# A change to a kernel

A Trainium2 kernel in raw Bass. Each change is traced through the code before it is run; then its result is given, and at the end why.

## The inputs

From the reference program:

~~~python
kernel_name = 'mk_macaron_d1_jaxref_r4_77d11f'
_drawn_inputs = setup_inputs
def setup_inputs(seed: int=0):
    np.random.seed(seed)
    _w = jnp.asarray
    def _L0_attn_setup():
        import jax, jax.numpy as jnp
        import numpy as np
        D_MODEL = 512
        N_HEAD = 16
        HEAD_DIM = D_MODEL // N_HEAD
        SCALE = 1.0 / HEAD_DIM ** 0.5
        key = jax.random.key(seed)
        kx, kq, kk, kv, ko = jax.random.split(key, 5)
        std = 1.0 / np.sqrt(D_MODEL)
        return {'x': jax.random.normal(kx, (2, 512, D_MODEL), dtype=jnp.float32), 'w_q': jax.random.normal(kq, (D_MODEL, D_MODEL), dtype=jnp.float32) * std, 'w_k': jax.random.normal(kk, (D_MODEL, D_MODEL), dtype=jnp.float32) * std, 'w_v': jax.random.normal(kv, (D_MODEL, D_MODEL), dtype=jnp.float32) * std, 'w_o': jax.random.normal(ko, (D_MODEL, D_MODEL), dtype=jnp.float32) * std}
    _L0_attn_in = _L0_attn_setup()
    def _L0_ffn_setup():
        import jax, jax.numpy as jnp
        import numpy as np
        @jax.custom_vjp
        def ste_sign(x):
            return jnp.sign(x)
        def _ste_fwd(x):
            return (jnp.sign(x), None)
        def _ste_bwd(_, g):
            return (g,)
        ste_sign.defvjp(_ste_fwd, _ste_bwd)
        D_MODEL = 512
        D_HIDDEN = 2048
        key = jax.random.key(seed)
        k_x, k_up, k_dn = jax.random.split(key, 3)
        x = jax.random.normal(k_x, (2, 512, D_MODEL), dtype=jnp.float32)
        up_weight = jax.random.normal(k_up, (D_HIDDEN, D_MODEL), dtype=jnp.float32) * 0.02
        down_weight = jax.random.normal(k_dn, (D_MODEL, D_HIDDEN), dtype=jnp.float32) * 0.02
        up_scale = jnp.ones((D_HIDDEN,), dtype=jnp.float32)
        down_scale = jnp.ones((D_MODEL,), dtype=jnp.float32)
        output_scale = jnp.ones((1,), dtype=jnp.float32)
        return {'x': x, 'up_weight': up_weight, 'down_weight': down_weight, 'up_scale': up_scale, 'down_scale': down_scale, 'output_scale': output_scale}
    _L0_ffn_in = _L0_ffn_setup()
    _d = {'L0_attn_x': _L0_attn_in['x'], 'L0_attn_w_q': _L0_attn_in['w_q'], 'L0_attn_w_k': _L0_attn_in['w_k'], 'L0_attn_w_v': _L0_attn_in['w_v'], 'L0_attn_w_o': _L0_attn_in['w_o'], 'L0_ffn_up_weight': _L0_ffn_in['up_weight'], 'L0_ffn_down_weight': _L0_ffn_in['down_weight'], 'L0_ffn_up_scale': _L0_ffn_in['up_scale'], 'L0_ffn_down_scale': _L0_ffn_in['down_scale'], 'L0_ffn_output_scale': _L0_ffn_in['output_scale']}
    _x0 = _d['L0_attn_x']
    _d['L0_attn_x'] = jax.random.normal(jax.random.fold_in(jax.random.key(seed), 1), (2, 2048, 512), dtype=_x0.dtype)
    del _x0
    return _d
def setup_inputs(seed=0):
    import zlib
    import numpy as np
    out = dict(_drawn_inputs(seed))
    spreads = {'L0_ffn_up_scale': (1.0, 0.2), 'L0_ffn_down_scale': (1.0, 0.2)}
    factors = {'L0_attn_w_q': 8.0, 'L0_attn_w_k': 8.0, 'L0_attn_w_v': 8.0, 'L0_attn_w_o': 8.0}
    for name, (base, spread) in spreads.items():
        noise = np.random.default_rng([zlib.crc32(name.encode()), seed]).standard_normal(out[name].shape)
        drawn = base * np.exp(spread * noise) if base else spread * noise
        out[name] = jnp.asarray(drawn.astype(out[name].dtype))
    for name, factor in factors.items():
        out[name] = (out[name] * factor).astype(out[name].dtype)
    return out
~~~

## The kernel

This version passes the check below. Parts that the changes do not touch are left out, as marked.

~~~python
import concourse.bass as bass
from concourse import mybir
from contextlib import ExitStack
F32 = mybir.dt.float32
F32R = mybir.dt.float32r
ALU = mybir.AluOpType
ACT = mybir.ActivationFunctionType
AX = mybir.AxisListType
P = 128
BATCH, SEQ, D, HID = 2, 2048, 512, 2048
TOK = BATCH * SEQ
HEADS, HD = 16, 32
SCALE = 1.0 / HD ** 0.5
EPS = 1e-5
CH = 512
NCH = TOK // CH
DT = D // P
HT = HID // P
KT = SEQ // P
QC = SEQ // CH
NH = BATCH * HEADS
# ... lines 22 to 24 left out
WO_AT, BIG_AT = 0, 16
# ... lines 26 to 30 left out
def f32(ap):
    return ap.bitcast(F32)
def flat(ap):
    return ap.rearrange("p a b -> p (a b)")
def chunk(ap, n):
    return ap[:, :, n * CH:(n + 1) * CH]
class Chip:
    def __init__(self, nc, ctx):
        self.nc, self.ctx = nc, ctx
        self.bank = [ctx.enter_context(nc.psum_tensor(f"bank{i}", [P, CH], F32)) for i in range(8)]
    def sb(self, name, at, shape, dt=F32):
        return self.nc.alloc_sbuf_tensor_at(name, shape, dt, offset=BASE + int(at * KIB))
    def sem(self, name):
        return self.ctx.enter_context(self.nc.semaphore(name))
# ... lines 45 to 48 left out
class Norm:
    def __init__(self, c, ones_mean):
# ... lines 51 to 57 left out
        self.dve, self.act, self.pe = c.sem("norm_dve"), c.sem("norm_act"), c.sem("norm_pe")
        self.first, self.first_squared = c.sem("norm_first"), c.sem("norm_first_squared")
# ... lines 60 to 92 left out
    def split_centred(self, dve, i, N, lo, hi):
        h = HALF[i]
        dve.wait_ge(self.act, N * NA + 1 + i)
        self.nc.vector.tensor_tensor(lo[:, h, :], self.cent[:, h, :], f32(hi[:, h, :]), ALU.subtract).then_inc(self.dve, 1)
# ... lines 97 to 110 left out
    def invert(self, dve, i, N, done, more=0):
# ... lines 112 to 138 left out
    def vector_first(self, dve, st):
        nc, x, work = self.nc, st.x[0], self.work
        for h, loaded in ((0, st.first_half), (1, st.loaded[0])):
            dve.wait_ge(loaded, 16)
            nc.vector.tensor_tensor(work[:, h, :], x[:, 2 * h, :], x[:, 2 * h + 1, :], ALU.add).then_inc(self.first, 1)
        dve.wait_ge(self.first, 2)
        nc.vector.tensor_tensor(self.sum[:], work[:, 0, :], work[:, 1, :], ALU.add).then_inc(self.dve, 2)
# ... lines 146 to 149 left out
        for h in range(2):
            nc.vector.tensor_tensor(self.cent[:, HALF[h], :], x[:, HALF[h], :], mean, ALU.subtract).then_inc(self.first, 1)
# ... lines 152 to 155 left out
    def vector_first_squares(self, dve):
        work = self.work
        for h in range(2):
            dve.wait_ge(self.first_squared, h + 1)
            self.nc.vector.tensor_tensor(work[:, 2 * h, :], work[:, 2 * h, :], work[:, 2 * h + 1, :], ALU.add).then_inc(self.first, 1)
        dve.wait_ge(self.first, 6)
        self.nc.vector.tensor_tensor(self.sum[:], work[:, 0, :], work[:, 2, :], ALU.add).then_inc(self.dve, 2)
# ... lines 163 to 194 left out
    def tensor(self, pe, k, N):
        nc = self.nc
        pe.wait_ge(self.dve, N * NV + (4, 11 if deferred(N) else 9)[k])
        out = (self.mean_ps, self.var_ps)[k]
        nc.tensor.matmul(out[:], self.ones[:], self.sum_hi[:], start=True, stop=False)
        nc.tensor.matmul(out[:], self.ones[:], self.sum_lo[:], start=False, stop=True).then_inc(self.pe, 1)
class Stream:
    def __init__(self, c, ones_mean):
# ... lines 203 to 207 left out
        self.norm = Norm(c, ones_mean)
        self.loaded = [c.sem(f"x_loaded{i}") for i in range(2)]
        self.stored, self.first_half = c.sem("x_stored"), c.sem("x_first_half")
# ... lines 211 to 214 left out
    def load_first(self, sp, src):
        for h, sem in ((0, self.first_half), (1, self.loaded[0])):
            sp.dma_start(self.x[0][:, HALF[h], :], chunk(src, 0)[:, HALF[h], :]).then_inc(sem, 16)
    def wait_loaded(self, eng, N):
        eng.wait_ge(self.loaded[N % 2], 16 * (N // 2 + 1))
    def wait_half(self, pe, N, h):
        pe.wait_ge(self.norm.dve, NV * N + (6 if deferred(N) else NV - 1) + h)
    def vector_norm(self, dve, k, N):
        self.norm.vector(dve, k, N, self.input(N)[:], self.lo[N % 2][:], self.hi[N % 2][:])
    def scalar_norm(self, act, k, N):
        self.norm.scalar(act, k, N, self.hi[N % 2][:])
class Signs:
    def __init__(self, c, tag, up_raw, down_raw, order, stages, stage_of):
# ... lines 228 to 232 left out
        self.loaded = [c.sem(f"{tag}_sign_loaded{i}") for i in range(len(stages))]
        self.made = [c.sem(f"{tag}_sign_made{q}") for q in range(len(order))]
        self.half, self.pool_half = c.sem(f"{tag}_sign_half"), c.sem(f"{tag}_sign_pool_half")
# ... lines 236 to 239 left out
    def wait_loaded(self, eng, q):
        eng.wait_ge(self.loaded[self.stage_of[q]], 16 * (len(self.before(q)) + 1))
# ... lines 242 to 251 left out
    def make(self, act, q):
        self.wait_loaded(act, q)
        self.nc.scalar.activation(self.piece(q), flat(self.stages[self.stage_of[q]][:]), ACT.Sign).then_inc(self.made[q], 1)
    def vector_make(self, dve, q, count):
# ... lines 256 to 259 left out
        self.nc.vector.scalar_tensor_tensor(self.piece(q), raw, 0.0, f32(self.piece(q)), ALU.is_gt, ALU.subtract).then_inc(self.made[q], 1)
    def pool_make(self, pool, q, count):
# ... lines 262 to 266 left out
        self.nc.gpsimd.tensor_tensor(self.piece(q), raw, f32(self.piece(q)), ALU.subtract).then_inc(self.made[q], 1)
class HeadOut:
    def __init__(self, c, att, sums_scr, inv_all):
        self.nc, self.att, self.sums_scr, self.inv_all = c.nc, att, sums_scr, inv_all
        self.raw, self.total = c.sb("head_raw", HEAD_AT, [P, CH]), c.sb("head_total", HEAD_AT + 2, [P, CH])
        self.tot_t, self.inv_t = c.sb("head_tot_t", HEAD_AT + 4.75, [P, KT]), c.sb("head_inv_t", HEAD_AT + 4.8125, [P, KT])
        self.out_copied, self.sums_copied = c.sem("head_out_copied"), c.sem("head_sums_copied")
        self.out_stored, self.sums_moved = c.sem("head_out_stored"), c.sem("head_sums_moved")
        self.inv_stored, self.divided = c.sem("head_inv_stored"), c.sem("head_divided")
    def copy_out(self, act, H, o_ps):
        if H > 0:
            act.wait_ge(self.out_stored, 16 * QC * H)
# ... lines 279 to 289 left out
    def move_sums(self, sp, H):
# ... lines 291 to 295 left out
        sp.dma_start(self.tot_t[:], self.sums_scr.rearrange("a (b c) -> (a b) c", c=KT)).then_inc(self.sums_moved, 16)
# ... lines 297 to 308 left out
class OProj:
    def __init__(self, c, st, att, wo, inv_all):
        self.nc, self.st, self.att, self.wo, self.inv_all = c.nc, st, att, wo, inv_all
# ... lines 312 to 315 left out
        self.loaded, self.scaled = c.sem("op_loaded"), c.sem("op_scaled")
        self.hi_done, self.lo_done = c.sem("op_hi_done"), c.sem("op_lo_done")
        self.ready, self.added = c.sem("op_ready"), c.sem("op_added")
# ... lines 319 to 329 left out
    def pool_scale(self, pool, m):
        pool.wait_ge(self.loaded, OP_LOADS * (m + 1))
        self.nc.gpsimd.tensor_tensor(flat(self.raw[:]), flat(self.raw[:]), flat(self.inv[m][:]), ALU.mult).then_inc(self.scaled, 1)
    def pool_split_lo(self, pool, m):
        pool.wait_ge(self.hi_done, m + 1)
        self.nc.gpsimd.tensor_tensor(flat(self.st.lo[m % 2][:]), flat(self.raw[:]), flat(f32(self.st.hi[m % 2][:])),
                                     ALU.subtract).then_inc(self.lo_done, 1)
    def scale(self, dve, m):
        dve.wait_ge(self.loaded, OP_LOADS * (m + 1))
        self.nc.vector.tensor_tensor(self.raw[:], self.raw[:], self.inv[m][:], ALU.mult).then_inc(self.scaled, 1)
    def split_hi(self, act, m):
        act.wait_ge(self.scaled, m + 1)
        self.nc.scalar.activation(self.st.hi[m % 2][:], self.raw[:], ACT.Copy).then_inc(self.hi_done, 1)
    def split_lo(self, dve, m):
        dve.wait_ge(self.hi_done, m + 1)
        self.nc.vector.tensor_tensor(self.st.lo[m % 2][:], self.raw[:], f32(self.st.hi[m % 2][:]),
                                     ALU.subtract).then_inc(self.lo_done, 1)
    def product(self, pe, m, t, steps=range(STEPS)):
# ... lines 348 to 358 left out
    def add(self, dve, m, t):
        dve.wait_ge(self.ready, DT * m + t + 1)
        x = self.st.x[m % 2][:, t, :]
        self.nc.vector.tensor_tensor(x, self.bank(t)[:], x, ALU.add).then_inc(self.added, 1)
RING, RAW, LAG = 4, 2, 3
class Ffn:
    def __init__(self, c, tag, N0, st, signs, x_out, vecs, oproj=None):
        self.nc, self.N0, self.st, self.signs, self.x_out, self.vecs, self.oproj = c.nc, N0, st, signs, x_out, vecs, oproj
# ... lines 367 to 371 left out
        self.up_ready, self.up_read = c.sem(f"{tag}_up_ready"), c.sem(f"{tag}_up_read")
        self.hid_ready, self.hid_used = c.sem(f"{tag}_hid_ready"), c.sem(f"{tag}_hid_used")
        self.scaled, self.out_done = c.sem(f"{tag}_scaled"), c.sem(f"{tag}_out_done")
        self.last_ready, self.last_out = c.sem(f"{tag}_last_ready"), c.sem(f"{tag}_last_out")
    def steps(self, n):
        if self.oproj is None and n == NCH - 1:
            return ({3: (0, 1), 4: (2, 3), 6: (4,), 8: (5, 6), 9: (7, 8), 11: (9,), 12: (10,), 13: (11, 12), 14: (13, 14, 15), 15: (16, 17)},
                    {6: (0,), 11: (1,), 14: (2, 3)}, {6: 0, 11: 1}, 2)
        if self.oproj is None and n == 0:
            return ({6: (0, 1), 7: (2, 3), 9: (4,), 10: (5, 6), 12: (7, 8), 13: (9, 10), 14: (11,), 15: (12, 13, 14, 15)},
                    {9: (0, 1), 11: (2,), 14: (3,)}, {9: 0, 14: 1}, 4)
        if self.oproj is None:
            return ({3: (0, 1), 4: (2, 3), 6: (4,), 8: (5, 6), 10: (7, 8), 11: (9, 10), 13: (11,), 14: (12,), 15: (13, 14, 15)},
                    {6: (0, 1), 8: (2,), 13: (3,)}, {6: 0, 13: 1}, 2)
        if n == 0:
            return ({8: (0, 1, 2, 3), 10: (4,), 11: (5, 6), 12: (7, 8, 9, 10), 14: (11,), 15: (12, 13, 14, 15)},
                    {10: (0, 1), 11: (2,), 14: (3,)}, {10: 0, 13: 1}, 4)
        if n == NCH - 2:
            return ({6: (0, 1, 2, 3), 8: (4,), 9: (5, 6, 7, 8), 10: (9,), 11: (10,), 12: (11, 12, 13), 13: (14, 15), 15: (16, 17)},
                    {8: (0,), 11: (1,), 13: (2, 3)}, {8: 0, 11: 1}, 2)
        return ({6: (0, 1, 2, 3), 8: (4,), 9: (5, 6), 10: (7, 8, 9, 10), 12: (11,), 13: (12,), 14: (13, 14, 15)},
                {8: (0, 1), 9: (2,), 12: (3,)}, {8: 0, 11: 1}, 2)
    def ahead(self, n):
        return self.oproj is None or n < NCH - 1
    def store(self, sp, n):
        sp.dma_start(chunk(self.x_out, n), self.st.out[:]).then_inc(self.st.stored, 16)
    def in_pieces(self, n):
        return self.oproj is not None and n == NCH - 1
    def store_pieces(self, sp, n):
        for dt in range(DT):
            sp.wait_ge(self.last_out, dt + 1)
            sp.dma_start(chunk(self.x_out, n)[:, dt, :], self.st.out[:, dt, :]).then_inc(self.st.stored, 16)
    def vector(self, dve, n, late={}, last_step=None):
        nc, st, N, oproj = self.nc, self.st, self.N0 + n, self.oproj
        dve_at, _, _, add_at = self.steps(n)
        for ht in range(HT):
# ... lines 408 to 410 left out
            nc.vector.tensor_tensor(self.hid_lo[:, ht % RING, :], self.hid[:, ht % RAW, :],
                                    f32(self.hid_hi[:, ht % RING, :]), ALU.subtract).then_inc(self.hid_ready, 1)
# ... lines 413 to 416 left out
            if self.ahead(n):
                if ht == (add_at if oproj else min(dve_at)):
                    st.wait_loaded(dve, N + 1)
                if oproj and add_at <= ht < add_at + DT:
                    oproj.add(dve, n + 1, ht - add_at)
                if oproj and ht == add_at + DT:
                    dve.wait_ge(oproj.added, DT * (n + 2))
                for k in dve_at.get(ht, ()):
                    st.vector_norm(dve, k, N + 1)
# ... lines 426 to 431 left out
        if N % NCH or self.oproj:
            dve.wait_ge(st.stored, 16 * (n + (NCH if self.oproj else 0)))
        x, down = st.x[N % 2], self.vecs["down"]
        if deferred(N):
            dve.wait_ge(st.norm.dve, NV * N + NV)
# ... lines 437 to 444 stand in the diff
                dve.wait_ge(self.last_ready, dt + 1)
            ins = nc.vector.scalar_tensor_tensor(st.out[:, dt, :], self.down_ps[dt][:], down[:, dt:dt + 1],
# ... lines 447 to 452 stand in the diff
        for ht in range(HT):
            act.wait_ge(self.up_ready, n * HT + ht + 1)
            if n * HT + ht >= RAW:
                act.wait_ge(self.hid_ready, n * HT + ht + 1 - RAW)
# ... lines 457 to 461 left out
            for step in late.get(ht, ()):
# ... lines 463 to 465 left out
            if self.ahead(n):
                for k in act_at.get(ht, ()):
# ... lines 468 to 470 left out
    def tensor(self, pe, n, free=None, early=None):
        nc, st, N, oproj, signs = self.nc, self.st, self.N0 + n, self.oproj, self.signs
        _, _, pe_at, add_at = self.steps(n)
        for ht in range(HT + LAG):
            if ht < HT:
                if n * HT + ht >= 2:
                    pe.wait_ge(self.up_read, n * HT + ht - 1)
                if n == 0 and ht % 4 == 0:
                    signs.wait_made(pe, ht // 4)
                for dt in range(DT):
                    if ht == 0 and dt % 2 == 0:
                        st.wait_half(pe, N, dt // 2)
                    for i, part in enumerate((st.hi, st.lo)):
                        ins = nc.tensor.matmul(self.up_ps[ht % 2][:], signs.up[:, ht // 4, dt, ht % 4 * P:(ht % 4 + 1) * P],
                                               part[N % 2][:, dt, :], start=(dt == 0 and i == 0),
                                               stop=(dt == DT - 1 and i == 1))
                ins.then_inc(self.up_ready, 1)
            if oproj and add_at <= ht < add_at + DT and self.ahead(n):
                oproj.product(pe, n + 1, ht - add_at)
            if ht == 1 and early:
                early(pe)
            if (n, ht) == (0, 2) and not oproj:
                st.norm.tensor(pe, 1, N)
            if ht in pe_at and not oproj and self.ahead(n):
                st.norm.tensor(pe, pe_at[ht], N + 1)
            h = ht - LAG
            if h >= 0:
                if h == 0 and n > 0:
                    pe.wait_ge(self.scaled, DT * n)
                if h == 0 and free:
                    free(pe)
                if n == 0 and h % 4 == 0:
                    signs.wait_made(pe, 4 + h // 4)
                pe.wait_ge(self.hid_ready, n * HT + h + 1)
                for dt in range(DT):
                    for i, part in enumerate((self.hid_hi, self.hid_lo)):
                        ins = nc.tensor.matmul(self.down_ps[dt][:], signs.down[:, h, dt * P:(dt + 1) * P],
                                               part[:, h % RING, :], start=(h == 0 and i == 0),
                                               stop=(h == HT - 1 and i == 1))
                    if h == HT - 1 and self.in_pieces(n):
                        ins.then_inc(self.last_ready, 1)
                if h < HT - 1 or not self.in_pieces(n):
                    ins.then_inc(self.hid_used, 1)
            if ht in pe_at and oproj and self.ahead(n):
                st.norm.tensor(pe, pe_at[ht], N + 1)
# ... lines 516 to 522 stand in the diff
        self.nc, self.st, self.w_st, self.qk_parts, self.v_scr, self.N0 = c.nc, st, w_st, qk_parts, v_scr, NCH
        self.w_hi, self.w_lo = c.sb("qkv_w_hi", BIG_AT, [P, 3, DT, D], F32R), c.sb("qkv_w_lo", BIG_AT + 24, [P, 3, DT, D], F32R)
        self.o_hi, self.o_lo = c.sb("qkv_o_hi", BIG_AT + 48, [P, QR, CH], F32R), c.sb("qkv_o_lo", BIG_AT + 56, [P, QR, CH], F32R)
# ... lines 526 to 537 stand in the diff
    def all_stored(self, eng, n):
        for s in range(QR):
            eng.wait_ge(self.stored[s], PER_O * n)
    def store(self, sp, n, t):
        s = t % QR
        if t < 8:
            sp.wait_ge(self.qk_read, 8 * n + t + 1)
            rows = slice((t % 4) * P, (t % 4 + 1) * P)
            for part, src in ((0, self.o_hi), (1, self.o_lo)):
                dst = self.qk_parts[t // 4][part][rows, n * CH:(n + 1) * CH]
                sp.dma_start(dst, f32(src[:, s, :])).then_inc(self.stored[s], 16)
        else:
            sp.wait_ge(self.v_read, 4 * n + t - 8 + 1)
            row = n * CH + (t - 8) * P
            sp.dma_start(self.v_scr[row:row + P, :], self.o_v[:, s, :]).then_inc(self.stored[s], 16)
    def slot_free(self, eng, n, t):
        if PER_O * n + BEFORE[t // 4] > 0:
            eng.wait_ge(self.stored[t % QR], PER_O * n + BEFORE[t // 4])
    def split_lo_weights(self, dve, i):
        w, cols = W_PARTS[i]
# ... lines 558 to 563 stand in the diff
        self.nc.scalar.activation(self.w_hi[:, w, :, cols], self.w_st[w][:, :, cols], ACT.Copy).then_inc(self.w_rounded, 1)
    def vector(self, dve, n, t):
        s = t % QR
        if t < 8:
            dve.wait_ge(self.act_read, n * 8 + t + 1)
# ... lines 569 to 575 stand in the diff
        act.wait_ge(self.out_ready, n * NT + t + 1)
        self.slot_free(act, n, t)
        if t < 8:
            self.nc.scalar.activation(self.o_hi[:, s, :], self.out_ps[s][:], ACT.Copy).then_inc(self.act_read, 1)
# ... lines 580 to 593 stand in the diff
            pe.wait_ge(self.v_read, 4 * (n - 1) + t + 1)
        for dt in range(DT):
            if t == 0 and dt % 2 == 0:
                st.wait_half(pe, N, dt // 2)
            for a, b in PARTS3:
                if which < 2:
                    left, right = w[a][:, which, dt, i * P:(i + 1) * P], parts[b][:, dt, :]
                else:
                    left, right = parts[b][:, dt, i * P:(i + 1) * P], w[a][:, which, dt, :]
                ins = self.nc.tensor.matmul(self.out_ps[t % QR][:], left, right,
                                            start=(dt == 0 and (a, b) == (0, 0)),
                                            stop=(dt == DT - 1 and (a, b) == (1, 0)))
# ... lines 606 to 627 stand in the diff
def all_joined(H):
# ... lines 629 to 635 stand in the diff
def pooled(H):
    return (0, 2, 4) if H == NH - 1 else tuple(range(0, KT, 2)) + ((KT - 1,) if H < NH - 2 else ())
def moved(H):
    return (1, 3, 5, 6, 7, 9, 10, 11) if H == NH - 1 else tuple(range(1, KT - 1, 2))
def in_place(H, kt):
    return kt in moved(H)[:CHAINS]
def direct(H):
    return tuple(kt for kt in range(KT) if kt not in pooled(H) and kt not in moved(H))
# ... lines 644 to 652 left out
class Attention:
    def __init__(self, c, qk_parts, v_scr, head_out, ident, ones_sum):
# ... lines 655 to 666 left out
        self.loaded = [c.sem(f"att_loaded{i}") for i in range(NB)]
        self.ones_set = c.sem("att_ones_set")
        self.m_ready, self.m_read = c.sem("att_m_ready"), c.sem("att_m_read")
        self.neg_dve, self.neg_pe, self.neg_loaded = c.sem("att_neg_dve"), c.sem("att_neg_pe"), c.sem("att_neg_loaded")
        self.s_ready, self.exp_done, self.p_used = c.sem("att_s_ready"), c.sem("att_exp_done"), c.sem("att_p_used")
        self.summed, self.dma_summed = c.sem("att_summed"), [c.sem(f"att_dma_summed{x}") for x in range(CHAINS)]
        self.chains_joined, self.sum_joined = c.sem("att_chains_joined"), c.sem("att_sum_joined")
        self.move_begun, self.t_ready = c.sem("att_move_begun"), c.sem("att_t_ready")
# ... lines 675 to 678 left out
    def turn_bank(self, H):
        return self.m_ps[m_bank(H, TURN_SLOT)]
    def load(self, sp, X):
        b, row, col = X % NB, X % HEADS * HD, X // HEADS * SEQ
        for which, st in ((0, self.q_st[b]), (1, self.k_st[b])):
            for i, part in enumerate(((0, 0, 1), (0, 1, 0))[which]):
                sp.dma_start(f32(st[i * HD:(i + 1) * HD, :]),
                             self.qk_parts[which][part][row:row + HD, col:col + SEQ]).then_inc(self.loaded[b], 16)
        sp.dma_start(self.v_st[b][:], self.v_scr[col:col + SEQ, row:row + HD].rearrange("(t p) d -> p t d", p=P)
                     ).then_inc(self.loaded[b], 16)
    def max_rows(self, sp, H):
        for r, rows in enumerate((self.neg_hi, self.neg_lo)):
            sp.wait_ge(self.neg_dve, NEG * H + 2 + r)
            sp.dma_start(f32(self.q_st[H % NB][KQ + r:KQ + r + 1, :].rearrange("o (t p) -> o t p", p=P)),
                         f32(rows[:])).then_inc(self.neg_loaded, 16)
    def head_free(self, sp, H):
        sp.wait_ge(self.s_ready, UNITS * H)
        sp.wait_ge(self.p_used, KT * H)
    def set_ones(self, b):
        self.nc.gpsimd.memset(f32(self.k_st[b][KQ:KM, :]), 1.0).then_inc(self.ones_set, 1)
    def add(self, pool, H, kt):
        i = pooled(H).index(kt)
        pool.wait_ge(self.exp_done, UNITS * H + QC * (kt + 1))
# ... lines 702 to 708 left out
        self.nc.gpsimd.tensor_tensor(self.acc[H % 2][:], a[:], self.prob[kt % PR][:], ALU.add).then_inc(self.summed, 1)
    def move(self, pool, H, kt):
        i = moved(H).index(kt)
        x = i % CHAINS
        pool.wait_ge(self.exp_done, UNITS * H + QC * (kt + 1))
        if i // CHAINS == 1:
            pool.wait_ge(self.p_used, KT * H + moved(H)[x] + 1)
# ... lines 716 to 718 left out
        self.nc.gpsimd.dma_start(self.dma_acc[H % 2][x][:], self.prob[kt % PR][:], accum_op=ALU.add).then_inc(self.dma_summed[x], 16)
    def join_chains(self, pool, H):
# ... lines 721 to 726 left out
        self.nc.gpsimd.dma_start(first[:], second[:], accum_op=ALU.add).then_inc(self.chains_joined, 16)
    def join_sum(self, pool, H):
# ... lines 729 to 733 left out
        self.nc.gpsimd.dma_start(self.dma_acc[H % 2][0][:], self.acc[H % 2][:], accum_op=ALU.add).then_inc(self.sum_joined, 16)
    def pool_tile(self, pool, H, kt):
        if kt in pooled(H) and kt != pooled(H)[0]:
            self.add(pool, H, kt)
        elif kt in moved(H) and not in_place(H, kt):
            self.move(pool, H, kt)
    def last_tile_taken(self, eng, q):
        H, kt = NH - 1, KT - PR + q
        eng.wait_ge(self.p_used, KT * H + kt + 1)
        if kt in moved(H):
# ... lines 744 to 749 left out
    def first_block(self, dve, n):
        self.reduce_block(dve, n, self.first_bank(n), n // UNITS, n % UNITS // QC, n % QC)
    def negate(self, dve, H):
# ... lines 753 to 755 left out
        self.nc.vector.tensor_reduce(self.neg_max[:], self.row_max[H % 2][:], axis=AX.X, op=ALU.max, negate=True).then_inc(self.neg_dve, 1)
    def rows_out(self, dve, H, t_ps):
# ... lines 758 to 760 left out
        self.nc.vector.tensor_copy(self.neg_hi[:], t_ps[0:KT, 0:P]).then_inc(self.neg_dve, 1)
        dve.wait_ge(self.neg_dve, NEG * H + 2)
        self.nc.vector.tensor_tensor(self.neg_lo[:], t_ps[0:KT, 0:P], f32(self.neg_hi[:]), ALU.subtract).then_inc(self.neg_dve, 1)
    def vector_tile(self, dve, H, kt):
        T = H + 1 + (kt + LEAD) // KT
        for q in range(QC):
# ... lines 767 to 775 stand in the diff
        if H == NH - 1 and kt == 12:
            self.head_out.invert(dve, H - 1)
    def tile_free(self, act, H, kt):
        if in_place(H, kt):
            if H >= 2:
# ... lines 781 to 783 left out
        if old < 0:
            old, h = old + KT, H - 1
# ... lines 786 to 789 left out
        act.wait_ge(self.p_used, KT * h + old + 1)
        if old in pooled(h):
            act.wait_ge(self.summed, adds_to(h, old))
        elif old in moved(h):
            act.wait_ge(self.dma_summed[moved(h).index(old) % CHAINS], 16 * moves_to(h, old))
    def scalar_tile(self, act, H, kt):
# ... lines 796 to 800 left out
        for q in range(QC):
            act.wait_ge(self.s_ready, UNITS * H + QC * kt + q + 1)
            self.nc.scalar.activation(into[:, q * CH:(q + 1) * CH], self.s_ps[(UNITS * H + kt * QC + q) % SR][:], ACT.Exp,
                                      scale=SCALE).then_inc(self.exp_done, 1)
            if q == 1 and H > 0 and kt == G:
                act.wait_ge(self.p_used, KT * H)
# ... lines 807 to 816 left out
    def first_maxima(self, pe, n):
# ... lines 818 to 824 left out
        if n == UNITS:
            pe.wait_ge(self.neg_dve, NEG)
        self.maxima(self.first_bank(n), T, n % UNITS // QC, n % QC)
    def transpose_max(self, pe, H, t_ps):
        pe.wait_ge(self.neg_dve, NEG * H + 1)
        self.nc.tensor.transpose(t_ps[0:KT, 0:P], self.neg_max[:], self.ident[:]).then_inc(self.neg_pe, 1)
    def out_tile(self, pe, H, kt):
        pe.wait_ge(self.exp_done, UNITS * H + QC * (kt + 1))
# ... lines 833 to 838 left out
        if kt in direct(H):
            if kt == direct(H)[0]:
                pe.wait_ge(self.m_read, UNITS * NH)
# ... lines 842 to 863 left out
    def bank_free(self, pe, H, at):
        old = at - MR
        if old == SUMS_SLOT and H == 0:
            old -= MR
        if old == SUMS_SLOT:
            pe.wait_ge(self.head_out.sums_copied, H)
        elif old == TURN_SLOT:
            pe.wait_ge(self.neg_dve, NEG * (H + 2))
        elif old < 0:
            pe.wait_ge(self.m_read, UNITS * (H + 1) + AHEAD + old + 1)
        else:
            pe.wait_ge(self.m_read, min(UNITS * (H + 1) + AHEAD + AT_SLOT[old] + 1, UNITS * NH))
    def tensor_group(self, pe, H, u, beside=None):
# ... lines 877 to 879 left out
        for kt in range(G * u, G * u + G):
            T = H + 1 + (kt + LEAD) // KT
            if kt == KT - LEAD and T < NH:
                pe.wait_ge(self.loaded[T % NB], PER * (T // NB + 1))
            for q in range(QC):
                if T < NH:
                    at = slot(QC * kt + q)
                    self.bank_free(pe, H, at)
                    self.maxima(self.m_ps[m_bank(H, at)], T, (kt + LEAD) % KT, q)
# ... lines 889 to 907 stand in the diff
        FIRST_FROM[_n, _t] = sum(k for at, k in FIRST_AT.items() if at < (_n, _t))
FIRST_TURN = (NCH - 1, 7)
FOUR_FROM = FIRST_FROM[NCH - 1, 0]
def macaron_kernel(nc, xT, w_qT, w_kT, w_vT, w_oT, upT, downT, up_scale, down_scale, output_scale, outT):
    ctx = ExitStack()
    with ctx:
# ... lines 914 to 921 left out
        sums_scr, inv_all = dram("prob_sums", [QC, CH]), dram("prob_inverse", [HEADS, TOK])
# ... lines 923 to 928 left out
        const_loaded, const_set, scale_set = c.sem("const_loaded"), c.sem("const_set"), c.sem("scale_set")
        st = Stream(c, ones_mean)
        norm = st.norm
        w_st = [c.sb(f"qkv_raw{w}", at, [P, DT, D]) for w, at in enumerate((WO_AT, WO_AT + 8, RAW_AT))]
        order1, order2 = (0, 4, 1, 5, 2, 6, 3, 7), (0, 1, 4, 5, 2, 6, 3, 7)
        signs1 = Signs(c, "ffn1", upT, downT, order1, w_st, {0: 0, 4: 1, 1: 2, 5: 0, 2: 1, 6: 2, 3: 0, 7: 1})
        ffn1 = Ffn(c, "ffn1", 0, st, signs1, x1, vecs)
        qkv = Qkv(c, st, w_st, qk_parts, v_scr)
        wo = [c.sb(f"wo_{part}", WO_AT + 8 * i, [P, DT, D], F32R) for i, part in enumerate(("hi", "lo"))]
        wo_raw = c.sb("wo_raw", HI0_AT, [P, DT, D])
        wo_loaded, wo_done = c.sem("wo_loaded"), c.sem("wo_done")
        head_out = HeadOut(c, att_scr, sums_scr, inv_all)
        att = Attention(c, qk_parts, v_scr, head_out, ident, ones_sum)
        oproj = OProj(c, st, att_scr.rearrange("(t p) n -> p t n", p=P), wo, inv_all)
        stage2 = (c.sb("sign_stage", HID_HI_AT, [P, DT, CH]), st.out, norm.cent, norm.work)
        signs2 = Signs(c, "ffn2", upT, downT, order2, stage2, {0: 0, 4: 0, 1: 1, 5: 1, 3: 1, 7: 1, 2: 2, 6: 3})
        ffn2 = Ffn(c, "ffn2", 2 * NCH, st, signs2, outT, vecs, oproj)
        LAST = NH - 1
        MAKE1 = {0: 4, 1: 1, 3: 5, 5: 2, 7: 6, 9: 3, 11: 7}
        MAKE2 = {2: 5, 4: 2, 5: 6, 7: 3, 10: 7}
        with nc.Block() as block:
            @block.sync
            def _(sp):
# ... lines 952 to 957 left out
                    signs1.load(sp, q)
                st.load(sp, 1, xT)
                for q in order1[4:]:
                    signs1.load(sp, q)
# ... lines 962 to 968 stand in the diff
                    if n == NCH - 2:
                        sp.wait_ge(st.stored, 16 * 2)
# ... lines 971 to 983 stand in the diff
                            att.load(sp, 0)
                        if n == 4 and t == 6:
                            att.load(sp, 1)
                        if (n, t) == FIRST_TURN:
                            att.max_rows(sp, 0)
                qkv.all_stored(sp, NCH)
                for H in range(NH):
                    if H > 0:
                        att.head_free(sp, H)
                    if H + 2 < NH:
# ... lines 994 to 996 left out
                    if H == LAST - 1:
                        oproj.load(sp, 0)
                        st.load(sp, 2 * NCH, x1)
                    if H == LAST:
# ... lines 1001 to 1006 left out
                    if H == LAST:
                        sp.wait_ge(oproj.scaled, 2)
# ... lines 1009 to 1016 left out
                sp.wait_ge(att.t_ready, NH)
# ... lines 1018 to 1020 left out
                sp.wait_ge(norm.dve, NV * 2 * NCH + 9)
# ... lines 1022 to 1026 left out
                head_out.store_inverse(sp, LAST)
                signs2.load(sp, 7)
                sp.wait_ge(head_out.out_stored, 16 * QC * NH)
                sp.wait_ge(head_out.inv_stored, 16 * NH)
                for n in range(NCH):
# ... lines 1032 to 1036 left out
                    sp.wait_ge(ffn2.out_done, n + 1)
                    if n < NCH - 2:
                        st.load(sp, 2 * NCH + n + 2, x1)
                    ffn2.store(sp, n)
                sp.wait_ge(st.stored, 16 * (2 * NCH + DT - 1))
            @block.gpsimd
            def _(pool):
                nc.gpsimd.memset(f32(ones_mean[:]), 1.0 / D)
                nc.gpsimd.memset(ones_sum[:], 1.0)
                nc.gpsimd.memset(ident[:], 0.0).then_inc(const_set, 1)
                pool.wait_ge(const_set, 1)
# ... lines 1048 to 1053 stand in the diff
                qkv.all_stored(pool, NCH)
                att.set_ones(2)
                pool.wait_ge(att.ones_set, NB)
                for H in range(NH):
                    for kt in range(KT):
                        if 0 < H < LAST and kt == 0:
                            att.join_chains(pool, H - 1)
                        if 0 < H < LAST and kt == 5:
                            att.join_sum(pool, H - 1)
                        att.pool_tile(pool, H, kt)
                        if H == 1 and kt == 9:
                            pool.wait_ge(wo_done, 1)
                            nc.gpsimd.tensor_tensor(flat(wo[1][:]), flat(wo_raw[:]), flat(f32(wo[0][:])), ALU.subtract).then_inc(wo_done, 1)
                        if H == LAST - 1 and kt == 7:
                            oproj.pool_scale(pool, 0)
                        if H == LAST - 1 and kt == 9:
                            oproj.pool_split_lo(pool, 0)
                        if H == LAST and kt == 5:
# ... lines 1072 to 1075 left out
            def _(dve):
                norm.vector_first(dve, st)
# ... lines 1078 to 1080 left out
                def norm_steps(N, *steps):
                    def run(e):
                        for k in steps:
                            st.vector_norm(e, k, N)
                    return run
# ... lines 1086 to 1101 stand in the diff
                    for t in range(NT):
# ... lines 1103 to 1110 stand in the diff
                            att.rows_out(dve, 0, att.m_ps[2])
                for H in range(NH):
                    for kt in range(KT):
                        att.vector_tile(dve, H, kt)
                        if H == LAST - 1 and kt == 15:
                            st.wait_loaded(dve, 2 * NCH)
                            oproj.add(dve, 0, 0)
                        if H == LAST and kt in (1, 3, 5):
                            oproj.add(dve, 0, (kt + 1) // 2)
                        if H == LAST and kt == 6:
                            dve.wait_ge(oproj.added, DT)
                            dve.wait_ge(att.t_ready, LAST)
                            for k in range(5):
                                st.vector_norm(dve, k, 2 * NCH)
                            norm.vector_high_and_square(dve, 2 * NCH, st.lo[0][:], st.hi[0][:])
                            for k in range(7, 12):
                                st.vector_norm(dve, k, 2 * NCH)
# ... lines 1128 to 1137 left out
            def _(act):
                signs1.make(act, 0)
                norm.scalar_first(act, st)
# ... lines 1141 to 1143 left out
                for n in range(NCH):
                    ffn1.scalar(act, n, MAKE1 if n == 0 else None, {3: (first_root,)} if n == 0 else {})
                act.wait_ge(ffn1.up_ready, NCH * HT)
                for i in range(DT):
                    qkv.round_weights(act, i)
                act.wait_ge(ffn1.hid_used, NCH * HT)
                for i in (DT, DT + 1):
                    qkv.round_weights(act, i)
                for n in range(NCH):
                    for t in range(NT):
                        qkv.scalar(act, n, t)
                for H in range(NH):
# ... lines 1156 to 1162 stand in the diff
                            oproj.split_hi(act, 0)
                st.scalar_norm(act, 3, 2 * NCH)
                att.last_tile_taken(act, 4)
                signs2.make(act, 4)
                act.wait_ge(att.p_used, KT * NH)
                head_out.copy_out(act, LAST, att.o_ps)
                signs2.wait_made(act, 4)
                def sums_late(e):
                    e.wait_ge(att.t_ready, NH)
                    head_out.copy_sums(e, LAST, att.sums_bank(LAST))
                def split_late(e):
                    oproj.split_hi(e, 1)
                def tiles_late(e):
                    for x in range(CHAINS):
                        e.wait_ge(att.dma_summed[x], 16 * all_moves(LAST, x))
# ... lines 1178 to 1181 left out
            def _(pe):
# ... lines 1183 to 1186 left out
                pe.wait_ge(ffn1.up_read, NCH * HT)
                for n in range(NCH):
                    for t in range(NT):
                        if n == 0 and 1 <= t <= 3:
                            pe.wait_ge(ffn1.scaled, DT * (NCH - 1) + (t if t < 3 else DT))
                        first, count = FIRST_FROM.get((n, t), 0), FIRST_AT.get((n, t), 0)
# ... lines 1193 to 1195 left out
                        qkv.tensor(pe, n, t, between)
# ... lines 1197 to 1200 left out
                pe.wait_ge(qkv.qk_read, 8 * NCH)
                pe.wait_ge(qkv.v_read, 4 * NCH)
                for H in range(NH):
                    for u in range(NG):
                        def beside(i):
                            t = u + 1 if H == LAST else 0
                            first = (H, u, i) == (LAST - 1, NG - 1, 0)
                            if first:
                                pe.wait_ge(att.m_read, UNITS * NH)
                                pe.wait_ge(wo_done, 2)
                            if (H, u, i) == (LAST, 0, 0):
                                pe.wait_ge(att.neg_dve, NEG * NH)
                            if (H, u) == (LAST - 1, NG - 1) or (H == LAST and u < 3):
                                oproj.product(pe, 0, t, range(STEPS * i // 8, STEPS * (i + 1) // 8))
                            if (H, u, i) == (LAST, 4, 3):
                                norm.tensor(pe, 0, 2 * NCH)
                            if (H, u, i) == (LAST, 7, 3):
                                norm.tensor(pe, 1, 2 * NCH)
                        att.tensor_group(pe, H, u, beside)
                for kt in range(KT - G, KT):
                    att.out_tile(pe, LAST, kt)
                def last_sums(e):
                    att.sums(e, LAST)
                def banks_read(e):
                    e.wait_ge(head_out.out_copied, NH)
                    e.wait_ge(head_out.sums_copied, NH)
                pe.wait_ge(att.exp_done, UNITS * NH)
                pe.wait_ge(head_out.sums_copied, LAST)
# ... lines 1229 to 1258 left out
~~~

## The check

Each version is built for the chip and then run in the instruction-level simulator with its race detector on. The run must end, and the outputs must be finite and agree with the reference within bounds. A version can fail by a data race, a semaphore race, a deadlock, NaN or inf, wrong values, a read of memory that it has not written, or a refusal by the build. The simulator fills memory that was never written with NaN and refuses most reads of bytes that still belong to an earlier tile.

## Change 1, to the kernel above

~~~diff
--- before.py
+++ after.py
@@ -437,8 +437,8 @@
             for dt in range(DT):
                 nc.vector.scalar_tensor_tensor(st.out[:, dt, :], self.down_ps[dt][:], down[:, dt:dt + 1],
                                                st.norm.inverse[N % 2][:], ALU.mult, ALU.mult).then_inc(self.scaled, 1)
-            dve.wait_ge(self.scaled, DT * (n + 1))
-            nc.vector.tensor_tensor(st.out[:], st.out[:], x[:], ALU.add).then_inc(self.out_done, 1)
+            if oproj or n < NCH - 1:
+                self.add_input(dve, n)
             return
         for dt in range(DT):
             if self.in_pieces(n):
@@ -447,6 +447,10 @@
                                                  x[:, dt, :], ALU.mult, ALU.add)
             if self.in_pieces(n):
                 ins.then_inc(self.last_out, 1)
+    def add_input(self, dve, n):
+        st = self.st
+        dve.wait_ge(self.scaled, DT * (n + 1))
+        self.nc.vector.tensor_tensor(st.out[:], st.out[:], st.x[(self.N0 + n) % 2][:], ALU.add).then_inc(self.out_done, 1)
     def scalar(self, act, n, make_at=None, late={}):
         nc, st, N, oproj = self.nc, self.st, self.N0 + n, self.oproj
         act_at = self.steps(n)[1]
@@ -516,7 +520,6 @@
 NT, QR = 12, 4
 PER_O = 80
 BEFORE = (0, 32, 64)
-LATE_SPLIT = {0: DT, 3: DT + 1}
 W_PARTS = [(0, slice(i * P, (i + 1) * P)) for i in range(DT)] + [(1, slice(0, D)), (2, slice(0, D))]
 class Qkv:
     def __init__(self, c, st, w_st, qk_parts, v_scr):
@@ -526,12 +529,18 @@
         self.o_v = c.sb("qkv_o_v", RAW_AT, [P, QR, CH])
         self.out_ps = c.bank[4:8]
         self.w_loaded, self.w_rounded, self.w_split = c.sem("qkv_w_loaded"), c.sem("qkv_w_rounded"), c.sem("qkv_w_split")
+        self.w_split_pool = c.sem("qkv_w_split_pool")
         self.out_ready, self.act_read = c.sem("qkv_out_ready"), c.sem("qkv_act_read")
         self.qk_read, self.v_read = c.sem("qkv_qk_read"), c.sem("qkv_v_read")
         self.stored = [c.sem(f"qkv_stored{i}") for i in range(QR)]
     DVE_AT = {-1: (0, 1, 2, 3), 1: (4,), 2: (5, 6), 3: (7, 8), 5: (9,), 6: (10,), 7: (11, 12, 13), 8: (14, 15), 10: (16, 17)}
     ACT_AT = {1: (0,), 5: (1,), 9: (2, 3)}
     PE_AT = {1: 0, 5: 1}
+    def steps(self, n):
+        if n == 0:
+            return ({2: (4,), 3: (5, 6), 4: (7, 8), 6: (9,), 7: (10,), 8: (11, 12, 13, 14, 15), 9: (16, 17)},
+                    {2: (0,), 6: (1,), 9: (2, 3)}, {2: 0, 6: 1})
+        return self.DVE_AT, self.ACT_AT, self.PE_AT
     def load_weights(self, sp, raw):
         for w in range(3):
             sp.dma_start(self.w_st[w][:], raw[w]).then_inc(self.w_loaded, 16)
@@ -558,6 +567,11 @@
         dve.wait_ge(self.w_rounded, i + 1)
         self.nc.vector.tensor_tensor(self.w_lo[:, w, :, cols], self.w_st[w][:, :, cols], f32(self.w_hi[:, w, :, cols]),
                                      ALU.subtract).then_inc(self.w_split, 1)
+    def pool_split_lo_weights(self, pool, i):
+        w, cols = W_PARTS[i]
+        pool.wait_ge(self.w_rounded, i + 1)
+        self.nc.gpsimd.tensor_tensor(flat(self.w_lo[:, w, :, cols]), flat(self.w_st[w][:, :, cols]), flat(f32(self.w_hi[:, w, :, cols])),
+                                     ALU.subtract).then_inc(self.w_split_pool, 1)
     def round_weights(self, act, i):
         w, cols = W_PARTS[i]
         act.wait_ge(self.w_loaded, 48)
@@ -569,7 +583,7 @@
             self.nc.vector.tensor_tensor(self.o_lo[:, s, :], self.out_ps[s][:], f32(self.o_hi[:, s, :]),
                                          ALU.subtract).then_inc(self.qk_read, 1)
         if n < NCH - 1:
-            for k in self.DVE_AT.get(t, ()):
+            for k in self.steps(n)[0].get(t, ()):
                 self.st.vector_norm(dve, k, self.N0 + n + 1)
     def scalar(self, act, n, t):
         s = t % QR
@@ -580,14 +594,16 @@
         else:
             self.nc.scalar.activation(self.o_v[:, s, :], self.out_ps[s][:], ACT.Copy).then_inc(self.v_read, 1)
         if n < NCH - 1:
-            for k in self.ACT_AT.get(t, ()):
+            for k in self.steps(n)[1].get(t, ()):
                 self.st.scalar_norm(act, k, self.N0 + n + 1)
     def tensor(self, pe, n, t, between=None):
         st, N = self.st, self.N0 + n
         w, parts = (self.w_hi, self.w_lo), (st.hi[N % 2], st.lo[N % 2])
         which, i = t // 4, t % 4
-        if n == 0 and (which == 0 or i == 0):
-            pe.wait_ge(self.w_split, i + 1 if which == 0 else DT + which)
+        if n == 0 and which == 0:
+            pe.wait_ge(self.w_split, i + 1)
+        elif n == 0 and i == 0:
+            pe.wait_ge(self.w_split_pool, which)
         if t >= QR:
             pe.wait_ge(self.qk_read, 8 * n + t - QR + 1)
         elif n > 0:
@@ -606,22 +622,22 @@
             if dt == 1 and between:
                 between(pe)
         ins.then_inc(self.out_ready, 1)
-        if n < NCH - 1 and t in self.PE_AT:
-            st.norm.tensor(pe, self.PE_AT[t], N + 1)
+        pe_at = self.steps(n)[2]
+        if n < NCH - 1 and t in pe_at:
+            st.norm.tensor(pe, pe_at[t], N + 1)
 NB = 3
 KQ, KM = 3 * HD, 3 * HD + 2
-LEAD, G = 4, 2
+LEAD, G = 5, 2
 NG = KT // G
 PR = 8
 SR, MR = 3, 4
 UNITS = KT * QC
 AHEAD = LEAD * QC
-SUMS_AFTER = 5
-SUMS_AT, TURN_AT = QC * G * (SUMS_AFTER + 1), QC * 7 * G
+SUMS_AFTER = TURN_AFTER = 5
+SUMS_AT = TURN_AT = QC * G * (SUMS_AFTER + 1)
 SLOTS = UNITS + 2
 CHAINS = 2
 PER = 7 * 16
-TURN = KT - LEAD + 1
 NEG = 3
 def sums_after(H):
     return SUMS_AFTER if H < NH - 1 else 2
@@ -629,7 +645,7 @@
     return H < NH - 2
 def slot(p):
     return p + (p >= SUMS_AT) + (p >= TURN_AT)
-SUMS_SLOT, TURN_SLOT = SUMS_AT, TURN_AT + 1
+TURN_SLOT, SUMS_SLOT = TURN_AT, SUMS_AT + 1
 AT_SLOT = {slot(p): p for p in range(UNITS)}
 def m_bank(H, at):
     return (SLOTS * H + at) % MR
@@ -767,9 +783,9 @@
             p = QC * kt + q
             if T < NH:
                 self.reduce_block(dve, UNITS * (H + 1) + AHEAD + p, self.m_ps[m_bank(H, slot(p))], T % 2, (kt + LEAD) % KT, q)
-            if kt == TURN - 1 and q == 0 and H + 1 < NH:
+            if kt == KT - LEAD and q == 0 and H + 1 < NH:
                 self.negate(dve, H + 1)
-        if kt == TURN and H + 1 < NH:
+        if kt == G * (TURN_AFTER + 1) - 1 and H + 1 < NH:
             self.rows_out(dve, H + 1, self.turn_bank(H))
         if H > 1 and kt == 2:
             self.head_out.invert(dve, H - 2)
@@ -889,19 +905,19 @@
                 self.scores(pe, H, kt, q)
                 if beside:
                     beside(QC * (kt - G * u) + q)
-        if G * u <= TURN < G * u + G and H + 1 < NH:
-            self.bank_free(pe, H, TURN_SLOT)
-            self.transpose_max(pe, H + 1, self.turn_bank(H))
         for kt in range(G * u - G, G * u):
             if kt >= 0:
                 self.out_tile(pe, H, kt)
             elif H > 0:
                 self.out_tile(pe, H - 1, KT + kt)
+        if u == TURN_AFTER and H + 1 < NH:
+            self.bank_free(pe, H, TURN_SLOT)
+            self.transpose_max(pe, H + 1, self.turn_bank(H))
         if u == sums_after(H) and H > 0:
             self.bank_free(pe, H, SUMS_SLOT)
             self.sums(pe, H - 1)
 FIRST_AT = {**{(4, t): 2 for t in range(8, NT)}, **{(n, t): 2 if t in (4, 11) else 1 for n in (5, 6) for t in range(NT)},
-            **{(7, t): 4 for t in range(7)}, (7, 9): 5, (7, 10): 5, (7, 11): 6}
+            **{(7, t): 4 for t in range(7)}, (7, 9): 6, (7, 10): 7, (7, 11): 7}
 FIRST_FROM = {}
 for _n in range(4, NCH):
     for _t in range(NT):
@@ -962,7 +978,7 @@
                 for q in order1[-3:]:
                     signs1.wait_made(sp, q)
                 qkv.load_weights(sp, (w_qT, w_kT, w_vT))
-                for n in range(NCH):
+                for n in range(NCH - 1):
                     sp.wait_ge(ffn1.out_done, n + 1)
                     if n < NCH - 2:
                         st.load(sp, n + 2, xT)
@@ -971,13 +987,18 @@
                         st.load(sp, NCH, x1)
                         st.load(sp, NCH + 1, x1)
                     ffn1.store(sp, n)
-                sp.wait_ge(st.stored, 16 * NCH)
+                sp.wait_ge(st.stored, 16 * (NCH - 1))
                 for n in range(NCH):
+                    if n == 1:
+                        sp.wait_ge(st.stored, 16 * NCH)
                     if n < NCH - 2:
                         sp.wait_ge(norm.dve, NV * (NCH + n + 1))
                         st.load(sp, NCH + n + 2, x1)
                     for t in range(NT):
                         qkv.store(sp, n, t)
+                        if (n, t) == (0, 5):
+                            sp.wait_ge(ffn1.out_done, NCH)
+                            ffn1.store(sp, NCH - 1)
                         if n == 4 and t == 2:
                             qkv.all_stored(sp, 4)
                             sp.wait_ge(att.ones_set, 2)
@@ -1048,6 +1069,9 @@
                 nc.gpsimd.affine_select(out=ident[:], in_=ident[:], compare_op=ALU.not_equal, fill=1.0,
                                         base=0, pattern=[[-1, P]], channel_multiplier=1).then_inc(const_set, 1)
                 pool.wait_ge(ffn1.hid_used, NCH * HT)
+                for i in (DT, DT + 1):
+                    qkv.pool_split_lo_weights(pool, i)
+                pool.wait_ge(qkv.w_split_pool, 2)
                 att.set_ones(0)
                 pool.wait_ge(norm.dve, NV * (NCH + 1) + 5)
                 att.set_ones(1)
@@ -1086,16 +1110,13 @@
                 def first_weights(e):
                     qkv.split_lo_weights(e, 0)
                     qkv.split_lo_weights(e, 1)
-                    st.wait_loaded(e, NCH + 1)
-                    for k in qkv.DVE_AT[-1]:
-                        st.vector_norm(e, k, NCH + 1)
                 for n in range(NCH):
                     late = {0: norm.vector_first_squares, 3: norm_steps(0, 11), 4: norm_steps(0, 12), 5: norm_steps(0, 13, 14, 15)}
                     ffn1.vector(dve, n, late if n == 0 else {}, first_weights if n == NCH - 1 else None)
                 for i in range(2, DT):
                     qkv.split_lo_weights(dve, i)
                 for n in range(NCH):
-                    if 0 < n < NCH - 1:
+                    if n < NCH - 1:
                         st.wait_loaded(dve, NCH + n + 1)
                         for k in qkv.DVE_AT[-1]:
                             st.vector_norm(dve, k, NCH + n + 1)
@@ -1103,8 +1124,8 @@
                         for b in range(FIRST_AT.get((n, t), 0)):
                             att.first_block(dve, FIRST_FROM[n, t] + b)
                         qkv.vector(dve, n, t)
-                        if n == 0 and t in LATE_SPLIT:
-                            qkv.split_lo_weights(dve, LATE_SPLIT[t])
+                        if n == 0 and t == 5:
+                            ffn1.add_input(dve, NCH - 1)
                         if (n, t) == (FIRST_TURN[0], FIRST_TURN[1] - 1):
                             att.negate(dve, 0)
                         if (n, t) == FIRST_TURN:
@@ -1156,7 +1177,8 @@
                     for kt in range(KT):
                         att.scalar_tile(act, H, kt)
                         if H == 1 and kt == 8:
-                            act.wait_ge(qkv.w_split, len(W_PARTS))
+                            act.wait_ge(qkv.w_split, DT)
+                            act.wait_ge(qkv.w_split_pool, 2)
                             act.wait_ge(wo_loaded, 16)
                             nc.scalar.activation(flat(wo[0][:]), flat(wo_raw[:]), ACT.Copy).then_inc(wo_done, 1)
                         if H == LAST - 1 and kt == 10:
~~~

### Trace

1. Hunks in order.
 - `Ffn.vector`: the last add moves into `add_input`, skipped for ffn1 at n = 7; touches `st.out`, `st.x[1]`, `scaled`, `out_done`.
 - `LATE_SPLIT` removed; `w_split_pool` added; `Qkv.steps(n)` gives n = 0 its own norm schedule.
 - `pool_split_lo_weights`: GpSimd writes `w_lo` parts 4 and 5.
 - `Qkv.vector`, `scalar`, `tensor`: use `steps`; PE waits on `w_split` or `w_split_pool`.
 - `LEAD` 4 to 5; `TURN_AT` = `SUMS_AT` = 48; `TURN_SLOT` 48, `SUMS_SLOT` 49; negate and rows_out at kt 11; transpose at u = 5 after the out tiles.
 - `FIRST_AT` tail 6, 7, 7.
 - SP: ffn1's chunk 7 is stored inside qkv at (0, 5); `st.stored` waits change.
 - Pool: two splits and a self-wait. DVE: `first_weights` loses the chunk 9 norm, the qkv loop regains it at n = 0, `add_input` at t = 5. ACT: wo wait changed.

2. Does the initial block count match the lead? `AHEAD` = 5·4 = 20, so 64 + 20 = 84 blocks are needed. Chunk 4 gives 4·2 = 8; chunks 5 and 6 give 14 each, 28; chunk 7 gives 7·4 = 28. That is 64 before t = 7, so `negate(0)` at (7, 6) still follows block 63. Then 6 + 7 + 7 = 20. The total is 84, and 20 is a multiple of `MR`, so the phase modulo four does not move.

3. Slots. `slot(p)` is p below 48 and p + 2 from 48. Slots 48 and 49 are skipped, `SLOTS` = 66. In group 5 PE writes slots 40 to 47, then the turn in 48, then the sums in 49; group 6 starts at slot 50. Issue order equals slot order.
 `bank_free` at 48: old = 44, waits m_read 64(H+1)+20+45. At 49: old = 45, count +46. At 50, 51: old 46, 47. At 52: old = 48 is `TURN_SLOT`, waits `NEG * (H + 2)`, reached by `rows_out(H + 1)`. At 53: old = 49, waits `sums_copied` H, or for H = 0 falls to 45. At slot 0 of the next head: old = -4 waits 64(H+1)+17, which is p = 60 of the previous head, slot 62. All agree.

4. Can the turn deadlock? DVE at kt = 11, q = 0 reduces p = 44, then runs `negate(H + 1)`. Blocks for T = H + 1 end at kt = 10, so all 64 precede it; block 44 belongs to T = H + 2 and uses the other `row_max` parity. PE issues maxima 44 to 47, `out_tile` 8 and 9, then `transpose_max`. DVE reduces 45 to 47 without needing the transpose, then enters `rows_out`. PE does not need `rows_out` until slot 52. No cycle.

5. The last heads. At H = 30, kt = 11 has T = 32, so maxima stop at p = 43. Count: 64·31 + 20 + 44 = 2048. `bank_free(48)` asks min(2049, 2048), reached. `negate(31)` still runs at kt = 11. At H = 31 there is no turn.
 `kt == KT - LEAD` now waits for head H + 2 at kt = 11; SP loads it after `head_free(H)`, which needs s_ready 64H and p_used 16H, finished in group 0. That closes.

6. The slot swap moves banks. Sums(29): (1980+49)%4 = 1, formerly 0; turn(31): 0, formerly 1. Sums(30) at H = 31: 2095%4 = 3, formerly 2. Sums(31): 2161%4 = 1, formerly 0, if `sums_bank` follows the next head's slot. Could these meet `oproj.product` or `norm.tensor` in the last head? `beside` keeps `neg_dve, NEG * NH` before t = 1, which orders the turn against it. The bank of `oproj.bank(t)`, the list `m_ps`, the norm banks, `sums` and `product` are left out. The Trainium skill's PSUM page makes two engines on one bank and quadrant an error even at different columns, so this is the open risk; no printed line shows a collision.

7. Pool split. `cols` is `slice(0, D)` for parts 4 and 5, so `flat` merges contiguous dimensions. Operands are SBUF only; GpSimd cannot reach PSUM, and none is used. The same instruction form already writes an F32R `wo[1]`. Pool waits `hid_used` 128 and then `w_rounded` 5 and 6, which ACT raises in that order. Both are reached before qkv depends on Pool.
 PE: `which == 1` waits one, `which == 2` waits two. DVE now raises `w_split` to 4 only; which = 0 waits 1 to 4. The wo wait was cut to `DT` plus two Pool splits.

8. Reuse of the raw weights. `w_st[2]` and `o_v` share `RAW_AT`. ACT first writes `o_v` at t = 8, after `out_ready` 9, and PE's t = 8 waits for both Pool splits. `wo[0]`, `wo[1]` overlay `w_st[0]`, `w_st[1]`; the ACT waits and the later `wo_done` cover both. Closed.

9. Norm schedule of chunk 9. DVE runs steps 0 to 3 before t = 0, then 4 at t = 2, 5–6 at 3, 7–8 at 4, 9 at 6, 10 at 7, 11–15 at 8, 16–17 at 9. All 18 appear once, in order. ACT 0 and PE 0 sit at t = 2, ACT 1 and PE 1 at t = 6. PE issues its norm after its tile's `out_ready`, so DVE can reach the step at that t. At t = 9 DVE's split may wait for ACT steps 2 and 3; ACT's t = 9 needs PE tile 9, which needs `qk_read` 6, already raised. No cycle.

10. Delayed residual. ffn1's chunk 7 scales into `st.out` and returns. The `first_weights` norm no longer sits before it. At (0, 5) `add_input` waits `scaled` 32 and reads `st.x[1]`. Can a load overwrite `x[1]`? Chunk 9 is loaded at n = 6, while chunk 7 already needs `x[1]` in the earlier code, so `input(9)` must be another buffer; `input` is left out. Chunk 10 is loaded before the add, after `norm.dve` for chunk 8, fitting reuse of chunk 8's buffer. Chunk 11 is loaded at n = 1, after `st.stored` 128, which follows `add_input`. No printed overwrite remains.

11. SP: `out_done` reaches 7 in the ffn1 loop, `stored` 112 is waited, and after `qkv.store(0, 5)` SP waits `out_done` 8. That store needs `qk_read` 6 from the same DVE t = 5, before the add. DVE does not wait on SP there. Chunk 7 of x1 is next read by load 15 at n = 5, after 128. Counts in ffn2 stay at 16·(n + 8).

12. Weighing. Slot arithmetic, block counts, split semaphores and the late residual all close. The riskiest new access is the sums matmul into its swapped bank during the last head: `bank_free(pe, H, SUMS_SLOT)` closes it against the maxima, while ordering against the o-projection banks lies in unprinted lines. With no fault shown in printed lines, the forecast is a pass with real doubt, a PSUM data race being the likeliest alternative.

Verdict before the run: it passes the check (chance of passing: 62 in 100).

### Result

The version failed with a data race.

~~~text
PsumBankConflict: PSUM bank conflict (core 0): PE WRITE(bank0) and the earlier DVE READ(bank0) both use PSUM bank 0, partitions 0-31, and nothing orders them: the earlier instruction is DVE instruction #2685 and engine PE is only synchronized with DVE instructions through #2683.
Prior Instruction I-8719 : DVE TensorTensor wait:S[att_neg_dve]>=95 out=[dt.float32r@att_neg_lo_112_set:[[128, 16], [1, 128]]] in=[dt.float32@bank0_set:[[512, 16], [1, 128]], dt.float32@att_neg_hi_111_set:[[128, 16], [1, 128]]] op=AluOpType.subtract  update:S[att_neg_dve]++1
Current Instruction I-31197 :  PE Matmult wait:S[op_lo_done]>=1 out=[dt.float32@bank0_set:[[512, 128], [1, 512]]] in=[dt.float32r@hi0_53_set:[[2048, 128], [1, 512]], dt.float32r@wo_hi_78_set:[[2048, 128], [1, 128]]] start_tensor_calc=True stop_tensor_calc=False tile_size=(128, 128) tile_position=(0, 0) 
~~~

## Trying a fix

The prior instruction is the second half of `rows_out(31)`: its wait 95 is `NEG * 31 + 2`. It reads bank 0. The PE matmul, waiting for `op_lo_done` 1, is likely `oproj.product(pe, 0, 0, ...)`, issued from (LAST - 1, NG - 1, 0). There `beside` waits only for `m_read` and `wo_done`; its wait for `NEG * NH` comes at (LAST, 0, 0), before tile 1. Before the change `TURN_SLOT` was 57, and (66·30 + 57) % 4 = 1. The changed slot line gives 48 and bank 0. A repair can order the last turn against tile 0 or return it to bank 1. Putting the sums back in slot 48 and the turn in slot 49 also returns every sums bank to its earlier residue, closing the same risk there.

~~~diff
--- before.py
+++ after.py
@@ -646,5 +646,5 @@
 def slot(p):
     return p + (p >= SUMS_AT) + (p >= TURN_AT)
-TURN_SLOT, SUMS_SLOT = TURN_AT, SUMS_AT + 1
+SUMS_SLOT, TURN_SLOT = SUMS_AT, TURN_AT + 1
 AT_SLOT = {slot(p): p for p in range(UNITS)}
 def m_bank(H, at):
~~~

The turn at slot 49 of head 30 falls in bank 1, which the existing wait at (LAST, 0, 0) guards, and the sums banks are those of the passing kernel. PE issues turn before sums, but `bank_free` waits for slots 45 and 44 separately. Slots 52 and 53 then wait for sums and turn, both issued in group 5, so no cycle appears. A later fault in the last head or `ffn2`, hidden so far, remains possible. Chance of passing: 82 in 100.

The patched version passed the check.

The run confirms that the turn in bank 1 no longer races; the patched version was not run on a chip. The patch cures the fault: `rows_out(31)` now reads bank 1, while tile 0 writes bank 0, and PE's wait at (LAST, 0, 0), which neither diff moves, stands before the later products. Which banks those products write is in left-out lines; that they leave bank 1 alone until that wait rests on the passing run. It gives up only the change's slot order, since PE issues the turn, slot 49, before the sums, slot 48. "closing the same risk there" guesses at left-out lines: no run reported a sums collision.

## Why change 1 failed

A PSUM bank that one engine reads must be ordered against another engine's write to it. The Trainium skill's PSUM page makes a simultaneous access to one bank and quadrant a hardware error with wrong reads, so a chip is exposed; whether the two would overlap in time there was not tested. `bank_free` does not help: it orders only later uses of the rotation, and for this turn there is none.

The trace in hindsight. Step 6 went wrong. It computed "turn(31): 0, formerly 1", then closed the turn with "`beside` keeps `neg_dve, NEG * NH` before t = 1, which orders the turn against it". That assumed t = 1 was the product to protect against. The printed `t = u + 1 if H == LAST else 0`, with the condition `(H, u) == (LAST - 1, NG - 1)`, runs t = 0 one group earlier, before that wait.

Step 4's "PE does not need `rows_out` until slot 52" is true for middle heads, but step 5 found that maxima stop at p = 43 when H = 30, so that wait is absent there. Step 12 then named the sums as the riskiest access; the fault was the turn. The suspected sums collision is not reported, and the patched version, which puts the sums back in slot 48, does not test it.

To carry over. When a change moves a rotating PSUM slot, recompute the bank of each use and check that its read is ordered before the first later write to that bank by another engine, especially where the rotation ends and its reuse wait no longer runs.
